# A change to a kernel

A Trainium2 kernel in Tile for eight cores. Each change is traced through the code before it is run; then its result is given, and at the end why.

## The inputs

From the reference program:

~~~python
kernel_name = 'mk_conv_preact_d2_conv_nchw32_r4_3a4aba'
~~~

The reference program's inputs, by name, type and shape, before any split over the cores:

~~~text
x: bfloat16 [8, 32, 128, 128]
L0_conv_weight: bfloat16 [32, 32, 3, 3]
L0_conv_bias: bfloat16 [32]
L1_conv_weight1: bfloat16 [32, 32, 36]
L1_conv_weight2: bfloat16 [32, 32, 36]
~~~

## The kernel

This version passes the check below.

~~~python
from contextlib import ExitStack
import numpy as np
from concourse import mybir
import concourse.bass as bass
from concourse.libnrt import PhysicalAddress, get_dma_mask_from_physical, logical_to_physical_core_id
A = mybir.AluOpType
AF = mybir.ActivationFunctionType
X = mybir.AxisListType.X
BF = mybir.dt.bfloat16
F32 = mybir.dt.float32
F16 = mybir.dt.float16
EPS = 1e-5
TAPS = [
    ((1, 1), [(0, 1.0)]),
    ((1, 2), [(15, 0.0317460335791111), (22, 0.9682539701461792)]),
    ((1, 0), [(18, 0.01587301678955555), (19, 0.01587301678955555), (25, 0.4841269850730896), (26, 0.4841269850730896)]),
    ((2, 1), [(16, 0.007936508394777775), (17, 0.02380952425301075), (23, 0.2420634925365448), (24, 0.726190447807312)]),
    ((0, 1), [(20, 0.02380952425301075), (21, 0.007936508394777775), (27, 0.726190447807312), (28, 0.2420634925365448)]),
]
def input_shard_spec():
    return {}
def _consts():
    k = np.arange(128)
    mg1 = (k[:, None] // 2 == k[None] // 2) / 16.0
    mg2 = ((k[:, None] % 32) // 2 == (k[None] % 32) // 2) / (64.0 * 512)
    mi2 = (k[:, None] % 32 == k[None] % 32) / (32.0 * 512)
    return np.concatenate([mg1, mg2, mi2], 1).astype(np.float32)
def kernel(tc, ins, outs):
    nc = tc.nc
    x, w0, b0, w1, w2 = (ins[k] for k in ("x", "L0_conv_weight", "L0_conv_bias", "L1_conv_weight1", "L1_conv_weight2"))
    o = outs[0]
    V, S, G, PE = nc.vector, nc.scalar, nc.gpsimd, nc.tensor
    ET = mybir.EngineType
    cn = nc.inline_tensor(_consts())
    with ExitStack() as es:
        sb = es.enter_context(tc.sbuf_pool(name="sb", bufs=1))
        tp = es.enter_context(tc.sbuf_pool(name="tp", bufs=2))
        t4 = es.enter_context(tc.sbuf_pool(name="t4", bufs=4))
        pc = es.enter_context(tc.tile_pool(name="pc", bufs=8, space=bass.MemoryType.PSUM))
        def T(shape, dt, name):
            return sb.tile(shape, dt, name=name)
        def bank():
            return pc.tile([128, 512], F32, name="pc")
        pid = nc.sync.partition_id()
        prev = (pid + 7) % 8
        nxt = (pid + 1) % 8
        es.enter_context(tc.manual_schedule(engines={ET.PE, ET.DVE, ET.Activation, ET.Pool, ET.SP}))
        al1 = T([128, 8, 2, 4], F32, "al1")
        alg = [T([128, 8, 4, 2], F32, f"alg{s}") for s in range(2)]
        ali = [T([128, 8, 4, 6], F32, f"ali{s}") for s in range(2)]
        alj = [T([128, 8, 4, 2], F32, f"alj{s}") for s in range(2)]
        rb = [T([128, 8, 4, 512], BF, f"rb{s}") for s in range(2)]
        ob = [T([128, 4, 512], BF, f"ob{s}") for s in range(2)]
        bufs = [al1[:]] + [t[:] for l in (alg, ali, alj, rb) for t in l]
        cc = es.enter_context(tc.collective(replica_groups=[list(range(8))], shared_outs=bufs, sems=35))
        sem = list(cc.sems)
        wn0 = T([32, 32, 9], BF, "wn0")
        wn = T([64, 32, 36], BF, "wn")
        bn = T([32, 1], BF, "bn")
        cst = T([128, 384], F32, "cst")
        S.dma_start(out=wn0[:], in_=w0.rearrange("o i a b -> o i (a b)"))
        S.dma_start(out=bn[:], in_=b0.rearrange("(o u) -> o u", u=1))
        S.dma_start(out=cst[:], in_=cn[:, :])
        mg1, mg2, mi2 = (cst[:, 128 * i:128 * i + 128] for i in range(3))
        xq = [T([128, 22, 128], BF, f"xq{s}") for s in range(2)]
        xr = [T([128, 4, 8, 128], BF, f"xr{s}") for s in range(2)]
        xvs = [x[4 * s:4 * s + 4].rearrange("b c h w -> (b c) h w") for s in range(2)]
        xps = [x[4 * s:4 * s + 4].rearrange("b c h w -> c b h w") for s in range(2)]
        for s in range(2):
            nc.sync.dma_start(out=xq[s][:, 3:19, :], in_=xvs[s][:, bass.ds(pid * 16, 16), :])
        for s in range(2):
            nc.sync.dma_start(out=xq[s][:, 0:3, :], in_=xvs[s][:, bass.ds(prev * 16 + 13, 3), :])
            nc.sync.dma_start(out=xq[s][:, 19:22, :], in_=xvs[s][:, bass.ds(nxt * 16, 3), :])
            if s == 0:
                nc.sync.dma_start(out=wn[0:32], in_=w1[:, :, :])
                nc.sync.dma_start(out=wn[32:64], in_=w2[:, :, :])
        def load_xr(after):
            for s in range(2):
                d, xp = xr[s], xps[s]
                for n, (dst, src) in enumerate((
                        (d[0:32, :, 2:8, :], xp[:, :, bass.ds(pid * 16, 6), :]),
                        (d[32:64], xp[:, :, bass.ds(pid * 16 + 2, 8), :]),
                        (d[64:96], xp[:, :, bass.ds(pid * 16 + 6, 8), :]),
                        (d[96:128, :, 0:6, :], xp[:, :, bass.ds(pid * 16 + 10, 6), :]),
                        (d[0:32, :, 0:2, :], xp[:, :, bass.ds(prev * 16 + 14, 2), :]),
                        (d[96:128, :, 6:8, :], xp[:, :, bass.ds(nxt * 16, 2), :]))):
                    i = nc.sync.dma_start(out=dst, in_=src)
                    if s == 0 and n == 0:
                        tc.add_manual_dep(i.ins, after.ins.name, mybir.DependencyInfo(mybir.DependencyClass.Sync, mybir.DependencyReason.DATA), reason="the small exchange goes ahead of these loads")
        epsb = T([128, 1], F32, "epsb")
        G.memset(epsb[:], EPS)
        warm = T([128, 1], F32, "warm")
        S.activation(warm[:], epsb[:], AF.Sqrt)
        ones = T([128, 128], F32, "ones")
        G.memset(ones[:], 1.0)
        ident = T([128, 128], F32, "ident")
        G.affine_select(out=ident[:], in_=ones[:], pattern=[[-1, 128]], base=0, channel_multiplier=1, compare_op=A.is_equal, fill=0.0)
        idb = T([128, 128], BF, "idb")
        G.tensor_copy(idb[:], ident[:])
        idh = T([32, 32], F16, "idh")
        G.tensor_copy(idh[:], ident[0:32, 0:32])
        sel = T([32, 4, 32], F32, "sel")
        G.tensor_copy(sel[:], ident[0:32, 0:32].unsqueeze(1).to_broadcast([32, 4, 32]))
        c1536 = T([128, 1], F32, "c1536")
        G.memset(c1536[:], 1536.0)
        zero = T([128, 64], F32, "zero")
        G.memset(zero[:], 0.0)
        Q = [T([128, 22, 130], F16, f"q{s}") for s in range(2)]
        Y = [T([128, 4, 8, 130], BF, f"y{s}") for s in range(2)]
        C1 = [T([128, 18, 130], BF, f"c1_{s}") for s in range(2)]
        RL = [T([128, 18, 130], BF, f"rl{s}") for s in range(2)]
        C2 = [T([128, 4, 512], BF, f"c2_{s}") for s in range(2)]
        for s in range(2):
            G.memset(Q[s][:, :, 0:130:129], 1536.0)
            G.memset(RL[s][:, :, 0:130:129], 0.0)
        sw1 = T([32, 1], F32, "sw1")
        V.tensor_reduce(out=sw1[:], in_=wn0[:].rearrange("p a b -> p (a b)"), axis=X, op=A.max, apply_absolute_value=True)
        dsw = T([32, 32], F32, "dsw")
        V.tensor_scalar(out=dsw[:], in0=ident[0:32, 0:32], scalar1=sw1[:], scalar2=None, op0=A.mult)
        psw = bank()
        PE.matmul(psw[:, 0:32], ones[0:32, :], dsw[:], start=True, stop=True)
        swb = T([128, 1], F32, "swb")
        V.reduce_max(out=swb[:], in_=psw[:, 0:32], axis=X)
        isw = T([128, 1], F32, "isw")
        V.reciprocal(out=isw[:], in_=swb[:])
        MAG = 12582912.0
        qf = T([32, 9, 32], F32, "qf")
        qn = T([32, 10, 32], F16, "qn")
        V.tensor_scalar(out=isw[:], in0=isw[:], scalar1=127.0, scalar2=None, op0=A.mult)
        V.tensor_scalar(out=qf[:], in0=wn0[:].rearrange("p i t -> p t i"), scalar1=isw[0:32, :], scalar2=MAG, op0=A.mult, op1=A.add)
        V.tensor_scalar(out=qf[:], in0=qf[:], scalar1=-MAG, scalar2=127.0, op0=A.add, op1=A.min)
        G.tensor_scalar(out=qn[:, 0:9, :], in0=qf[:], scalar1=-127.0, scalar2=None, op0=A.max)
        qs = T([32, 32], F32, "qs")
        V.tensor_reduce(out=qs[:], in_=qn[:, 0:9, :].rearrange("p t i -> p i t"), axis=X, op=A.add)
        V.tensor_scalar(out=qn[:, 9, :], in0=qs[:], scalar1=-1.0, scalar2=None, op0=A.mult)
        off = T([128, 512], F16, "off")
        G.memset(off[:], 1536.0)
        bnf = T([32, 1], F32, "bnf")
        G.tensor_copy(bnf[:], bn[:])
        pbq = bank()
        PE.matmul(pbq[:, 0:1], sel[:].rearrange("p g c -> p (g c)"), bnf[:], start=True, stop=True)
        bcor = T([128, 1], F32, "bcor")
        S.activation(bcor[:], pbq[:, 0:1], AF.Identity)
        pid_g = nc.gpsimd.partition_id()
        mtab = T([128, 2, 8], F32, "mtab")
        G.memset(mtab[:], 1.0)
        G.memset(mtab[:, 0, 0:1], 0.0)
        G.memset(mtab[:, 1, 7:8], 0.0)
        mk = T([128, 2], F32, "mk")
        G.tensor_copy(mk[:], mtab[:, :, bass.ds(pid_g, 1)].rearrange("p a u -> p (a u)"))
        cmk = T([128, 2], F32, "cmk")
        G.tensor_scalar(out=cmk[:], in0=mk[:], scalar1=-1.0, scalar2=1.0, op0=A.mult, op1=A.add)
        cmq = T([128, 2], F32, "cmq")
        G.tensor_scalar(out=cmq[:], in0=cmk[:], scalar1=1536.0, scalar2=None, op0=A.mult)
        st1 = T([128, 2, 4], F32, "st1")
        own = [xq[s][:, 3:19, :].rearrange("p h w -> p (h w)") for s in range(2)]
        for s in range(2):
            f = [tp.tile([128, 1024], BF, name=f"fold{k}") for k in range(2)]
            ops = (A.max, A.min)
            for k in range(2):
                V.tensor_tensor(out=f[k][:], in0=own[s][:, 0:1024], in1=own[s][:, 1024:2048], op=ops[k])
            n = 512
            while n >= 128:
                for k in range(2):
                    V.tensor_tensor(out=f[k][:, 0:n], in0=f[k][:, 0:n], in1=f[k][:, n:2 * n], op=ops[k])
                n //= 2
            V.tensor_reduce(out=st1[:, s, 2:3], in_=f[0][:, 0:128], axis=X, op=A.max)
            V.tensor_reduce(out=st1[:, s, 3:4], in_=f[1][:, 0:128], axis=X, op=A.min)
        V.tensor_scalar(out=st1[:, :, 3], in0=st1[:, :, 3], scalar1=-1.0, scalar2=None, op0=A.mult)
        WL0 = T([128, 10, 32], F16, "WL0")
        WL = [T([128, 5, 32], BF, f"WLd{i}") for i in range(2)]
        junk = T([128, 512], BF, "junk")
        G.memset(junk[:], 0.0)
        def warmup(p, n):
            for _ in range(n):
                PE.matmul(p[:], junk[:, 0:128], junk[:], start=True, stop=True)
        def spread(dst, src, row, e, taps):
            p0 = bank()
            for t in range(taps):
                for g in range(4):
                    PE.matmul(p0[32 * g:32 * g + 32, 32 * t:32 * t + 32], src[row:row + 32, t, :], e, start=True, stop=True)
            S.activation(dst[:].rearrange("p t o -> p (t o)"), p0[:, 0:32 * taps], AF.Identity)
        for s in range(2):
            pf = bank()
            for j in range(16):
                PE.matmul(pf[:, 0:128], own[s][:, 128 * j:128 * j + 128], idb[:], start=j == 0, stop=j == 15)
            jk = tp.tile([128, 2048], BF, name="jk")
            S.activation(jk[:], own[s], AF.Square, scale=float(1.0 / np.sqrt(2048.0)), accum_out=st1[:, s, 1:2])
            fs = tp.tile([128, 128], F32, name="fs")
            S.activation(fs[:], pf[:, 0:128], AF.Identity, scale=1.0 / 2048)
            pm1 = bank()
            PE.matmul(pm1[:, 0:1], fs[:], ones[:, 0:1], start=True, stop=True)
            S.activation(st1[:, s, 0:1], pm1[:, 0:1], AF.Identity)
            if s == 0:
                spread(WL0, qn, 0, idh[:], 10)
        def exch(al, st, k):
            cc.remote_dma_broadcast_einops(al, st, remote_sem=sem[k], repeat="R p f -> S p R f")
            cc.wait_inc(sem[k], 16, acquire=[al])
        def fl(ap):
            return ap.rearrange("p r a b -> p r (a b)")
        exch(fl(al1[:]), st1[:].rearrange("p s k -> p (s k)"), 0)
        acc = T([64, 5, 32], F32, "acc")
        kn = T([64, 5, 32], BF, "kn")
        for n in range(4):
            for t, (_, terms) in enumerate(TAPS):
                if n < len(terms):
                    k, c = terms[n]
                    dst = kn[:, t, :] if n == len(terms) - 1 else acc[:, t, :]
                    if n == 0:
                        V.tensor_scalar(out=dst, in0=wn[:, :, k], scalar1=c, scalar2=None, op0=A.mult)
                    else:
                        V.scalar_tensor_tensor(out=dst, in0=wn[:, :, k], scalar=c, in1=acc[:, t, :], op0=A.mult, op1=A.add)
        def moments(pref, mat, al):
            n, k = al.shape[2], al.shape[3]
            pg = bank()
            PE.matmul(pg[:, 0:8 * n * k], mat, al.rearrange("p r s k -> p (r s k)"), start=True, stop=True)
            mm = T([128, n, 2], F32, pref + "mm")
            V.tensor_reduce(out=mm[:], in_=pg[:, 0:8 * n * k].rearrange("p (r s k) -> p s k r", r=8, s=n)[:, :, 0:2, :], axis=X, op=A.add)
            nv = T([128, n], F32, pref + "nv")
            V.tensor_tensor(out=nv[:], in0=mm[:, :, 0], in1=mm[:, :, 0], op=A.mult)
            V.tensor_tensor(out=nv[:], in0=mm[:, :, 1], in1=nv[:], op=A.subtract)
            sd = T([128, n], F32, pref + "sd")
            S.activation(sd[:], nv[:], AF.Sqrt, bias=epsb[:])
            return mm, sd
        def recip(pref, sd, n):
            r = T([128, n], F32, pref + "r")
            V.reciprocal(out=r[:], in_=sd[:])
            return r
        mx = T([128, 2, 2], F32, "mx")
        mxi = V.tensor_reduce(out=mx[:], in_=al1[:, :, :, 2:4].rearrange("p r s k -> p s k r"), axis=X, op=A.max)
        load_xr(mxi)
        mm1, sd1 = moments("g1", mg1, al1[:])
        mean = mm1[:, :, 0]
        va = T([128, 2], F32, "va")
        vb = T([128, 2], F32, "vb")
        nm = T([128, 2], F32, "nm")
        V.tensor_tensor(out=va[:], in0=mx[:, :, 0], in1=mean, op=A.subtract)
        V.tensor_tensor(out=vb[:], in0=mx[:, :, 1], in1=mean, op=A.add)
        V.tensor_scalar(out=nm[:], in0=mean, scalar1=-1.0, scalar2=None, op0=A.mult)
        V.tensor_tensor(out=va[:], in0=va[:], in1=vb[:], op=A.max)
        r1 = recip("g1", sd1, 2)
        vm = T([128, 1], F32, "vm")
        V.tensor_tensor(out=va[:], in0=va[:], in1=r1[:], op=A.mult)
        V.tensor_tensor(out=vm[:], in0=va[:, 0:1], in1=va[:, 1:2], op=A.max)
        dg = T([128, 128], F32, "dg")
        V.tensor_scalar(out=dg[:], in0=ident[:], scalar1=vm[:], scalar2=None, op0=A.mult)
        pd = bank()
        PE.matmul(pd[:, 0:128], ones[:], dg[:], start=True, stop=True)
        sx = T([128, 1], F32, "sx")
        V.reduce_max(out=sx[:], in_=pd[:, 0:128], axis=X)
        isx = T([128, 1], F32, "isx")
        V.reciprocal(out=isx[:], in_=sx[:])
        qa = T([128, 2], F32, "qa")
        V.tensor_scalar(out=qa[:], in0=r1[:], scalar1=isx[:], scalar2=127.0, op0=A.mult, op1=A.mult)
        qb = T([128, 2], F32, "qb")
        for s in range(2):
            V.scalar_tensor_tensor(out=qb[:, s:s + 1], in0=nm[:, s:s + 1], scalar=qa[:, s:s + 1], in1=c1536[:], op0=A.mult, op1=A.add)
        sc = T([128, 1], F32, "sc")
        V.tensor_scalar(out=sc[:], in0=sx[:], scalar1=swb[:], scalar2=1.0 / 16129.0, op0=A.mult, op1=A.mult)
        for i in range(2):
            spread(WL[i], kn, 32 * i, idb[32 * i:32 * i + 32, 32 * i:32 * i + 32], 5)
        def quant(s):
            def p1(lo, hi, act):
                v, i = Q[s][:, lo:hi, 1:129], xq[s][:, lo:hi, :]
                if act:
                    S.activation(v, i, AF.Identity, scale=qa[:, s:s + 1], bias=qb[:, s:s + 1])
                else:
                    V.tensor_scalar(out=v, in0=i, scalar1=qa[:, s:s + 1], scalar2=qb[:, s:s + 1], op0=A.mult, op1=A.add)
            def p2(lo, hi):
                v = Q[s][:, lo:hi, 1:129]
                V.tensor_scalar(out=v, in0=v, scalar1=1663.0, scalar2=1409.0, op0=A.min, op1=A.max)
            def mask(lo, hi, e):
                v = Q[s][:, lo:hi, 1:129]
                V.tensor_scalar(out=v, in0=v, scalar1=mk[:, e:e + 1], scalar2=cmq[:, e:e + 1], op0=A.mult, op1=A.add)
            if s == 0:
                p1(14, 22, True)
                p1(0, 14, False)
                p2(0, 14)
                mask(0, 3, 0)
                p2(14, 22)
                mask(19, 22, 1)
            else:
                p1(0, 22, True)
                p2(0, 22)
                mask(0, 3, 0)
                mask(19, 22, 1)
        stg = [T([128, 4, 2], F32, f"stg{s}") for s in range(2)]
        def xbias(s, halo):
            for i in range(4):
                v = xr[s][:, i].rearrange("p (a two) w -> p a two w", two=2)[:, 0:4:3] if halo else xr[s][:, i, 2:6, :]
                G.tensor_scalar(out=v, in0=v, scalar1=bcor[:], scalar2=None, op0=A.add)
        def c0_mm(s, halo, warm=0):
            p = [bank() for _ in range(4)]
            warmup(p[0], warm)
            def taps(lo, hi):
                for t in range(lo, hi):
                    dy, dx = t // 3, t % 3
                    for i in range(4):
                        rows = slice(32 * i, 32 * i + 32)
                        for q in range(4):
                            b = 4 * q + dy
                            if t == 9:
                                rhs = off[rows, :]
                            elif halo:
                                rhs = Q[s][rows, b:b + 8, dx:dx + 128].rearrange("p (a two) w -> p a two w", two=2)[:, 0:4:3]
                            else:
                                rhs = Q[s][rows, b + 2:b + 6, dx:dx + 128]
                            PE.matmul(p[i][32 * q:32 * q + 32, :], WL0[rows, t, :], rhs, start=t == 0, stop=t == 9)
            return p, taps
        def c0_own(s, p, i):
            yo = Y[s][:, i, 2:6, 1:129]
            V.scalar_tensor_tensor(out=yo, in0=p[i][:].rearrange("p (a w) -> p a w", w=128), scalar=sc[:], in1=xr[s][:, i, 2:6, :],
                                   op0=A.mult, op1=A.add, accum_out=stg[s][:, i, 0:1])
            jk = t4.tile([128, 4, 128], BF, name="jk4")
            S.activation(jk[:], yo, AF.Square, accum_out=stg[s][:, i, 1:2])
        def c0_exch(s):
            exch(fl(alg[s][:]), stg[s][:].rearrange("p a b -> p (a b)"), 1 + s)
        def c0_halo(s, p):
            for i in range(4):
                for e in range(2):
                    V.scalar_tensor_tensor(out=Y[s][:, i, 6 * e:6 * e + 2, 1:129], in0=p[i][:, 256 * e:256 * e + 256].rearrange("p (a w) -> p a w", w=128),
                                           scalar=sc[:], in1=xr[s][:, i, 6 * e:6 * e + 2, :], op0=A.mult, op1=A.add)
            for e, row in ((0, 1), (1, 6)):
                g = slice(0, 32) if e == 0 else slice(96, 128)
                v = Y[s][g, :, row, 1:129]
                V.tensor_scalar(out=v, in0=v, scalar1=mk[g, e:e + 1], scalar2=None, op0=A.mult)
        W1s = [T([128, 4, 5, 32], BF, f"W1_{s}") for s in range(2)]
        mob = [T([128, 4, 2], BF, f"mob{s}") for s in range(2)]
        def gn2(s):
            mm, sd = moments(f"g2{s}", mg2, alg[s][:])
            G.tensor_tensor(out=Y[s][:, :, :, 0:130:129], in0=zero[:].rearrange("p (i a b) -> p i a b", i=4, b=2),
                            in1=mm[:, :, 0:1].unsqueeze(3).to_broadcast([128, 4, 8, 2]), op=A.add)
            for e in range(2):
                G.tensor_scalar(out=mob[s][:, :, e], in0=mm[:, :, 0], scalar1=cmk[:, e:e + 1], scalar2=None, op0=A.mult)
            r = recip(f"g2{s}", sd, 4)
            for i in range(4):
                if i < 2:
                    V.tensor_scalar(out=W1s[s][:, i], in0=WL[0][:], scalar1=r[:, i:i + 1], scalar2=None, op0=A.mult)
                else:
                    S.activation(W1s[s][:, i], WL[0][:], AF.Identity, scale=r[:, i:i + 1])
        def c1_own(s, warm=0):
            p = [bank() for _ in range(4)]
            warmup(p[0], warm)
            for t, ((dy, dx), _) in enumerate(TAPS):
                for q in range(4):
                    rows = slice(32 * q, 32 * q + 32)
                    for i in range(4):
                        last = t == 4 and q in (1, 2)
                        PE.matmul(p[q][32 * i:32 * i + 32, :], W1s[s][rows, i, t, :], Y[s][rows, i, 1 + dy:5 + dy, dx:dx + 128], start=t == 0, stop=last)
            for i in range(4):
                for q, t, e, c in ((0, 4, 0, 0), (3, 3, 1, 384)):
                    rows = slice(32 * q, 32 * q + 32)
                    PE.matmul(p[q][32 * i:32 * i + 32, c:c + 128], W1s[s][rows, i, t, :], mob[s][rows, i, e:e + 1].to_broadcast([32, 128]), start=False, stop=True)
            return p
        bsi = [T([128, 4, 6], F32, f"bsi{s}") for s in range(2)]
        def c1_post(s, p):
            for q in range(4):
                d = C1[s][:, 1 + 4 * q:5 + 4 * q, 1:129]
                S.activation(d, p[q][:].rearrange("p (a w) -> p a w", w=128), AF.Identity)
                V.bn_stats(out=bsi[s][:, q, :], in_=d)
            exch(fl(ali[s][:]), bsi[s][:].rearrange("p a b -> p (a b)"), 3 + s)
        def c1_halo(s):
            p = [bank() for _ in range(2)]
            for t, ((dy, dx), _) in enumerate(TAPS):
                for e, q, b in ((0, 0, 0), (1, 3, 5)):
                    rows = slice(32 * q, 32 * q + 32)
                    for i in range(4):
                        PE.matmul(p[e][32 * i:32 * i + 32, 0:128], W1s[s][rows, i, t, :], Y[s][rows, i, b + dy, dx:dx + 128], start=t == 0, stop=t == 4)
            for e in range(2):
                S.activation(C1[s][:, 17 * e, 1:129], p[e][:, 0:128], AF.Identity, scale=mk[:, e:e + 1])
        W2a = [T([128, 5, 32], BF, f"W2a{s}") for s in range(2)]
        W2b = [T([128, 5, 32], BF, f"W2b{s}") for s in range(2)]
        moi = [T([128, 2], BF, f"moi{s}") for s in range(2)]
        def in1(s):
            mv = T([128, 2], F32, f"imv{s}")
            V.bn_aggr(out=mv[:], in_=ali[s][:].rearrange("p r a b -> p (r a b)"))
            m = mv[:, 0:1]
            sd = T([128, 1], F32, f"isd{s}")
            S.activation(sd[:], mv[:, 1:2], AF.Sqrt, bias=epsb[:])
            G.tensor_scalar(out=C1[s][:, :, 0:130:129], in0=zero[:, 0:36].rearrange("p (a b) -> p a b", b=2), scalar1=m, scalar2=None, op0=A.add)
            G.tensor_scalar(out=moi[s][:], in0=cmk[:], scalar1=m, scalar2=None, op0=A.mult)
            nmk = T([128, 2], F32, f"nmk{s}")
            G.tensor_scalar(out=nmk[:], in0=mk[:], scalar1=m, scalar2=-1.0, op0=A.mult, op1=A.mult)
            V.tensor_scalar(out=RL[s][:, 1:17, 1:129], in0=C1[s][:, 1:17, 1:129], scalar1=m, scalar2=0.0, op0=A.subtract, op1=A.max)
            r = T([128, 1], F32, f"ir{s}")
            V.reciprocal(out=r[:], in_=sd[:])
            V.tensor_scalar(out=W2a[s][:], in0=WL[1][:], scalar1=r[:], scalar2=0.2, op0=A.mult, op1=A.mult)
            V.tensor_scalar(out=W2b[s][:], in0=WL[1][:], scalar1=r[:], scalar2=0.8, op0=A.mult, op1=A.mult)
            for e in range(2):
                V.tensor_scalar(out=RL[s][:, 17 * e, 1:129], in0=C1[s][:, 17 * e, 1:129], scalar1=nmk[:, e:e + 1], scalar2=0.0, op0=A.add, op1=A.max)
        stj = [T([128, 4, 2], F32, f"stj{s}") for s in range(2)]
        def c2_mm(s, warm=0):
            p = [bank() for _ in range(4)]
            warmup(p[0], warm)
            n = 0
            for src, w in ((C1[s], W2a[s]), (RL[s], W2b[s])):
                for t, ((dy, dx), _) in enumerate(TAPS):
                    for i in range(4):
                        rows = slice(32 * i, 32 * i + 32)
                        for q in range(4):
                            PE.matmul(p[i][32 * q:32 * q + 32, :], w[rows, t, :], src[rows, 4 * q + dy:4 * q + dy + 4, dx:dx + 128], start=n == 0, stop=n == 9 and q in (1, 2))
                    n += 1
            for i in range(4):
                rows = slice(32 * i, 32 * i + 32)
                for q, t, e, c in ((0, 4, 0, 0), (3, 3, 1, 384)):
                    PE.matmul(p[i][32 * q:32 * q + 32, c:c + 128], W2a[s][rows, t, :], moi[s][rows, e:e + 1].to_broadcast([32, 128]), start=False, stop=True)
            return p
        def c2_post(s, p):
            for i in range(4):
                S.activation(C2[s][:, i, :], p[i][:], AF.Identity, accum_out=stj[s][:, i, 0:1])
                jk = t4.tile([128, 512], BF, name="jk5")
                V.scalar_tensor_tensor(out=jk[:], in0=C2[s][:, i, :], scalar=1.0, in1=C2[s][:, i, :], op0=A.mult, op1=A.mult, accum_out=stj[s][:, i, 1:2])
            exch(fl(alj[s][:]), stj[s][:].rearrange("p a b -> p (a b)"), 5 + s)
        def in2(s):
            mm, sd = moments(f"i2{s}", mi2, alj[s][:])
            r = recip(f"i2{s}", sd, 4)
            ab = T([128, 3, 4], F32, f"jab{s}")
            V.tensor_scalar(out=ab[:, 0, :], in0=r[:], scalar1=0.8, scalar2=None, op0=A.mult)
            V.scalar_tensor_tensor(out=ab[:, 1, :], in0=mm[:, :, 0], scalar=-0.8, in1=r[:], op0=A.mult, op1=A.mult)
            V.tensor_scalar(out=ab[:, 2, :], in0=r[:], scalar1=0.2, scalar2=None, op0=A.mult)
            for i in range(4):
                rl = t4.tile([128, 512], BF, name="rl2")
                c = C2[s][:, i, :]
                c2 = t4.tile([128, 512], BF, name="c2n")
                S.activation(rl[:], c, AF.Relu, bias=ab[:, 1, i:i + 1], scale=ab[:, 0, i:i + 1])
                (G if i else V).tensor_scalar(out=c2[:], in0=c, scalar1=mm[:, i, 0:1], scalar2=ab[:, 2, i:i + 1], op0=A.subtract, op1=A.mult)
                c2v = c2[:].rearrange("p (a w) -> p a w", w=128)
                V.tensor_tensor(out=c2v, in0=c2v, in1=Y[s][:, i, 2:6, 1:129], op=A.add)
                V.tensor_tensor(out=ob[s][:, i, :], in0=c2[:], in1=rl[:], op=A.add)
        def gather(s):
            ov = o[4 * s:4 * s + 4].rearrange("i c (r q a) w -> r q c i (a w)", r=8, q=4)
            def store(src, r):
                for q in range(4):
                    nc.sync.dma_start(out=ov[r, q], in_=src[32 * q:32 * q + 32])
            for arm in tc.SwitchCoreId([ET.Pool, ET.SP]):
                lg = arm.logical
                r = lg % 8
                base = lg - r
                dphys = logical_to_physical_core_id(base, arm.node_id_4, trn_type="TRN2")
                pa = PhysicalAddress.from_phys(dphys)
                mask = get_dma_mask_from_physical(arm.pa.phys, dphys)
                if r == 0:
                    store(ob[s][:], 0)
                    for q in range(1, 8):
                        sp = logical_to_physical_core_id(base + q, arm.node_id_4, trn_type="TRN2")
                        tot = bin(get_dma_mask_from_physical(sp, dphys)).count("1")
                        cc.wait_inc(sem[7 + 7 * s + q - 1], tot, acquire=[rb[s][:, q]])
                        store(rb[s][:, q], q)
                else:
                    cc.remote_dma(rb[s][:, r].rearrange("p a b -> p (a b)"), ob[s][:].rearrange("p a b -> p (a b)"), remote_sem=sem[7 + 7 * s + r - 1], pid=pa.pnc, routing_id=pa.rid, dma_engine_mask=mask, local_sem=sem[21 + 7 * s + r - 1])
                    if s == 1:
                        for z in range(2):
                            cc.wait_inc(sem[21 + 7 * z + r - 1], bin(mask).count("1"), acquire_for_writing=[ob[z][:]], block_collective=True)
        quant(0)
        xbias(0, False)
        xbias(0, True)
        xbias(1, False)
        pa_, ta = c0_mm(0, False, warm=5)
        ta(0, 10)
        ph, th = c0_mm(0, True)
        th(0, 10)
        quant(1)
        for i in range(4):
            c0_own(0, pa_, i)
        c0_exch(0)
        xbias(1, True)
        pb_, tb = c0_mm(1, False)
        tb(0, 10)
        c0_halo(0, ph)
        gn2(0)
        pa1 = c1_own(0, warm=3)
        for i in range(3):
            c0_own(1, pb_, i)
        c1_post(0, pa1)
        c1_halo(0)
        c0_own(1, pb_, 3)
        c0_exch(1)
        pbh, tbh = c0_mm(1, True)
        tbh(0, 10)
        in1(0)
        gn2(1)
        pa2 = c2_mm(0)
        c0_halo(1, pbh)
        pb1 = c1_own(1)
        c2_post(0, pa2)
        c1_post(1, pb1)
        in2(0)
        gather(0)
        c1_halo(1)
        in1(1)
        pb2 = c2_mm(1, warm=3)
        c2_post(1, pb2)
        in2(1)
        gather(1)
~~~

## The check

Each version is built for the chip and then run in the instruction-level simulator with its race detector on. The run must end, and the outputs must be finite and agree with the reference within bounds. A version can fail by a data race, a semaphore race, a deadlock, NaN or inf, wrong values, a read of memory that it has not written, or a refusal by the build. The simulator fills memory that was never written with NaN and refuses most reads of bytes that still belong to an earlier tile. Tile gives a tile its slot at its first write; tiles of one tag take their slots in the order in which the code first writes them, while other ready work may be reordered; a deadlock over slots is found when the kernel is built.

## Change 1, to the kernel above

~~~diff
--- before.py
+++ after.py
@@ -36,11 +36,12 @@
         sb = es.enter_context(tc.sbuf_pool(name="sb", bufs=1))
         tp = es.enter_context(tc.sbuf_pool(name="tp", bufs=2))
         t4 = es.enter_context(tc.sbuf_pool(name="t4", bufs=4))
-        pc = es.enter_context(tc.tile_pool(name="pc", bufs=8, space=bass.MemoryType.PSUM))
+        px = es.enter_context(tc.tile_pool(name="px", bufs=4, space=bass.MemoryType.PSUM))
+        py = es.enter_context(tc.tile_pool(name="py", bufs=4, space=bass.MemoryType.PSUM))
         def T(shape, dt, name):
             return sb.tile(shape, dt, name=name)
-        def bank():
-            return pc.tile([128, 512], F32, name="pc")
+        def bank(pool=None):
+            return (pool or px).tile([128, 512], F32, name="px" if pool in (None, px) else "py")
         pid = nc.sync.partition_id()
         prev = (pid + 7) % 8
         nxt = (pid + 1) % 8
@@ -90,7 +91,7 @@
         epsb = T([128, 1], F32, "epsb")
         G.memset(epsb[:], EPS)
         warm = T([128, 1], F32, "warm")
-        S.activation(warm[:], epsb[:], AF.Sqrt)
+        S.activation(warm[:], epsb[:], AF.Abs_reciprocal_sqrt)
         ones = T([128, 128], F32, "ones")
         G.memset(ones[:], 1.0)
         ident = T([128, 128], F32, "ident")
@@ -129,7 +130,7 @@
         V.tensor_scalar(out=isw[:], in0=isw[:], scalar1=127.0, scalar2=None, op0=A.mult)
         V.tensor_scalar(out=qf[:], in0=wn0[:].rearrange("p i t -> p t i"), scalar1=isw[0:32, :], scalar2=MAG, op0=A.mult, op1=A.add)
         V.tensor_scalar(out=qf[:], in0=qf[:], scalar1=-MAG, scalar2=127.0, op0=A.add, op1=A.min)
-        G.tensor_scalar(out=qn[:, 0:9, :], in0=qf[:], scalar1=-127.0, scalar2=None, op0=A.max)
+        V.tensor_scalar(out=qn[:, 0:9, :], in0=qf[:], scalar1=-127.0, scalar2=None, op0=A.max)
         qs = T([32, 32], F32, "qs")
         V.tensor_reduce(out=qs[:], in_=qn[:, 0:9, :].rearrange("p t i -> p i t"), axis=X, op=A.add)
         V.tensor_scalar(out=qn[:, 9, :], in0=qs[:], scalar1=-1.0, scalar2=None, op0=A.mult)
@@ -150,22 +151,20 @@
         G.tensor_copy(mk[:], mtab[:, :, bass.ds(pid_g, 1)].rearrange("p a u -> p (a u)"))
         cmk = T([128, 2], F32, "cmk")
         G.tensor_scalar(out=cmk[:], in0=mk[:], scalar1=-1.0, scalar2=1.0, op0=A.mult, op1=A.add)
+        mkh = T([128, 2], F32, "mkh")
+        G.memset(mkh[:], 1.0)
+        G.tensor_copy(mkh[0:32, 0:1], mk[0:32, 0:1])
+        G.tensor_copy(mkh[96:128, 1:2], mk[96:128, 1:2])
+        bch = T([128, 2], F32, "bch")
+        G.tensor_scalar(out=bch[:], in0=mkh[:], scalar1=bcor[:], scalar2=0.0, op0=A.mult, op1=A.add)
         cmq = T([128, 2], F32, "cmq")
         G.tensor_scalar(out=cmq[:], in0=cmk[:], scalar1=1536.0, scalar2=None, op0=A.mult)
         st1 = T([128, 2, 4], F32, "st1")
         own = [xq[s][:, 3:19, :].rearrange("p h w -> p (h w)") for s in range(2)]
         for s in range(2):
-            f = [tp.tile([128, 1024], BF, name=f"fold{k}") for k in range(2)]
-            ops = (A.max, A.min)
-            for k in range(2):
-                V.tensor_tensor(out=f[k][:], in0=own[s][:, 0:1024], in1=own[s][:, 1024:2048], op=ops[k])
-            n = 512
-            while n >= 128:
-                for k in range(2):
-                    V.tensor_tensor(out=f[k][:, 0:n], in0=f[k][:, 0:n], in1=f[k][:, n:2 * n], op=ops[k])
-                n //= 2
-            V.tensor_reduce(out=st1[:, s, 2:3], in_=f[0][:, 0:128], axis=X, op=A.max)
-            V.tensor_reduce(out=st1[:, s, 3:4], in_=f[1][:, 0:128], axis=X, op=A.min)
+            for k, op in ((2, A.max), (3, A.min)):
+                jm = tp.tile([128, 2048], BF, name="jm")
+                V.tensor_scalar(out=jm[:], in0=own[s], scalar1=1.0, scalar2=None, op0=A.mult, op1=op, accum_out=st1[:, s, k:k + 1])
         V.tensor_scalar(out=st1[:, :, 3], in0=st1[:, :, 3], scalar1=-1.0, scalar2=None, op0=A.mult)
         WL0 = T([128, 10, 32], F16, "WL0")
         WL = [T([128, 5, 32], BF, f"WLd{i}") for i in range(2)]
@@ -180,19 +179,19 @@
                 for g in range(4):
                     PE.matmul(p0[32 * g:32 * g + 32, 32 * t:32 * t + 32], src[row:row + 32, t, :], e, start=True, stop=True)
             S.activation(dst[:].rearrange("p t o -> p (t o)"), p0[:, 0:32 * taps], AF.Identity)
-        for s in range(2):
-            pf = bank()
+        pf = bank()
+        for s in range(2):
             for j in range(16):
-                PE.matmul(pf[:, 0:128], own[s][:, 128 * j:128 * j + 128], idb[:], start=j == 0, stop=j == 15)
+                PE.matmul(pf[:, 128 * s:128 * s + 128], own[s][:, 128 * j:128 * j + 128], idb[:], start=j == 0, stop=j == 15)
             jk = tp.tile([128, 2048], BF, name="jk")
             S.activation(jk[:], own[s], AF.Square, scale=float(1.0 / np.sqrt(2048.0)), accum_out=st1[:, s, 1:2])
-            fs = tp.tile([128, 128], F32, name="fs")
-            S.activation(fs[:], pf[:, 0:128], AF.Identity, scale=1.0 / 2048)
-            pm1 = bank()
-            PE.matmul(pm1[:, 0:1], fs[:], ones[:, 0:1], start=True, stop=True)
-            S.activation(st1[:, s, 0:1], pm1[:, 0:1], AF.Identity)
-            if s == 0:
-                spread(WL0, qn, 0, idh[:], 10)
+        fs = T([128, 256], F32, "fs")
+        S.activation(fs[:], pf[:, 0:256], AF.Identity, scale=1.0 / 2048)
+        pm1 = bank()
+        for s in range(2):
+            PE.matmul(pm1[:, s:s + 1], fs[:, 128 * s:128 * s + 128], ones[:, 0:1], start=True, stop=True)
+        S.activation(st1[:, :, 0], pm1[:, 0:2], AF.Identity)
+        spread(WL0, qn, 0, idh[:], 10)
         def exch(al, st, k):
             cc.remote_dma_broadcast_einops(al, st, remote_sem=sem[k], repeat="R p f -> S p R f")
             cc.wait_inc(sem[k], 16, acquire=[al])
@@ -210,9 +209,11 @@
                         V.tensor_scalar(out=dst, in0=wn[:, :, k], scalar1=c, scalar2=None, op0=A.mult)
                     else:
                         V.scalar_tensor_tensor(out=dst, in0=wn[:, :, k], scalar=c, in1=acc[:, t, :], op0=A.mult, op1=A.add)
-        def moments(pref, mat, al):
+        for i in range(2):
+            spread(WL[i], kn, 32 * i, idb[32 * i:32 * i + 32, 32 * i:32 * i + 32], 5)
+        def moments(pref, mat, al, pool=None):
             n, k = al.shape[2], al.shape[3]
-            pg = bank()
+            pg = bank(pool)
             PE.matmul(pg[:, 0:8 * n * k], mat, al.rearrange("p r s k -> p (r s k)"), start=True, stop=True)
             mm = T([128, n, 2], F32, pref + "mm")
             V.tensor_reduce(out=mm[:], in_=pg[:, 0:8 * n * k].rearrange("p (r s k) -> p s k r", r=8, s=n)[:, :, 0:2, :], axis=X, op=A.add)
@@ -220,16 +221,17 @@
             V.tensor_tensor(out=nv[:], in0=mm[:, :, 0], in1=mm[:, :, 0], op=A.mult)
             V.tensor_tensor(out=nv[:], in0=mm[:, :, 1], in1=nv[:], op=A.subtract)
             sd = T([128, n], F32, pref + "sd")
-            S.activation(sd[:], nv[:], AF.Sqrt, bias=epsb[:])
+            S.activation(sd[:], nv[:], AF.Abs_reciprocal_sqrt, bias=epsb[:])
             return mm, sd
         def recip(pref, sd, n):
-            r = T([128, n], F32, pref + "r")
-            V.reciprocal(out=r[:], in_=sd[:])
-            return r
+            return sd
         mx = T([128, 2, 2], F32, "mx")
         mxi = V.tensor_reduce(out=mx[:], in_=al1[:, :, :, 2:4].rearrange("p r s k -> p s k r"), axis=X, op=A.max)
         load_xr(mxi)
+        pw = bank(py)
+        warmup(pw, 3)
         mm1, sd1 = moments("g1", mg1, al1[:])
+        warmup(pw, 5)
         mean = mm1[:, :, 0]
         va = T([128, 2], F32, "va")
         vb = T([128, 2], F32, "vb")
@@ -246,6 +248,7 @@
         V.tensor_scalar(out=dg[:], in0=ident[:], scalar1=vm[:], scalar2=None, op0=A.mult)
         pd = bank()
         PE.matmul(pd[:, 0:128], ones[:], dg[:], start=True, stop=True)
+        warmup(pw, 2)
         sx = T([128, 1], F32, "sx")
         V.reduce_max(out=sx[:], in_=pd[:, 0:128], axis=X)
         isx = T([128, 1], F32, "isx")
@@ -257,9 +260,11 @@
             V.scalar_tensor_tensor(out=qb[:, s:s + 1], in0=nm[:, s:s + 1], scalar=qa[:, s:s + 1], in1=c1536[:], op0=A.mult, op1=A.add)
         sc = T([128, 1], F32, "sc")
         V.tensor_scalar(out=sc[:], in0=sx[:], scalar1=swb[:], scalar2=1.0 / 16129.0, op0=A.mult, op1=A.mult)
-        for i in range(2):
-            spread(WL[i], kn, 32 * i, idb[32 * i:32 * i + 32, 32 * i:32 * i + 32], 5)
+        sch = T([128, 2], F32, "sch")
+        G.tensor_scalar(out=sch[:], in0=mkh[:], scalar1=sc[:], scalar2=0.0, op0=A.mult, op1=A.add)
         def quant(s):
+            z = s
+            s = z // 2
             def p1(lo, hi, act):
                 v, i = Q[s][:, lo:hi, 1:129], xq[s][:, lo:hi, :]
                 if act:
@@ -272,13 +277,19 @@
             def mask(lo, hi, e):
                 v = Q[s][:, lo:hi, 1:129]
                 V.tensor_scalar(out=v, in0=v, scalar1=mk[:, e:e + 1], scalar2=cmq[:, e:e + 1], op0=A.mult, op1=A.add)
-            if s == 0:
-                p1(14, 22, True)
-                p1(0, 14, False)
-                p2(0, 14)
-                mask(0, 3, 0)
-                p2(14, 22)
-                mask(19, 22, 1)
+            if z == 0:
+                p1(13, 20, True)
+                p1(2, 13, False)
+                p2(2, 13)
+                mask(2, 3, 0)
+                p2(13, 20)
+                mask(19, 20, 1)
+            elif z == 1:
+                for lo in (0, 20):
+                    p1(lo, lo + 2, True)
+                for lo, e in ((0, 0), (20, 1)):
+                    p2(lo, lo + 2)
+                    mask(lo, lo + 2, e)
             else:
                 p1(0, 22, True)
                 p2(0, 22)
@@ -286,14 +297,20 @@
                 mask(19, 22, 1)
         stg = [T([128, 4, 2], F32, f"stg{s}") for s in range(2)]
         def xbias(s, halo):
-            for i in range(4):
-                v = xr[s][:, i].rearrange("p (a two) w -> p a two w", two=2)[:, 0:4:3] if halo else xr[s][:, i, 2:6, :]
-                G.tensor_scalar(out=v, in0=v, scalar1=bcor[:], scalar2=None, op0=A.add)
-        def c0_mm(s, halo, warm=0):
-            p = [bank() for _ in range(4)]
+            if halo:
+                for e in range(2):
+                    v = xr[s][:, :, 6 * e:6 * e + 2, :]
+                    G.tensor_scalar(out=v, in0=v, scalar1=mkh[:, e:e + 1], scalar2=bch[:, e:e + 1], op0=A.mult, op1=A.add)
+            else:
+                for i in range(4):
+                    v = xr[s][:, i, 2:6, :]
+                    G.tensor_scalar(out=v, in0=v, scalar1=1.0, scalar2=bcor[:], op0=A.mult, op1=A.add)
+        def c0_mm(s, halo, pool, warm=0):
+            p = [bank(pool) for _ in range(4)]
             warmup(p[0], warm)
             def taps(lo, hi):
-                for t in range(lo, hi):
+                for n in range(lo, hi):
+                    t = (n + 9) % 10
                     dy, dx = t // 3, t % 3
                     for i in range(4):
                         rows = slice(32 * i, 32 * i + 32)
@@ -305,7 +322,7 @@
                                 rhs = Q[s][rows, b:b + 8, dx:dx + 128].rearrange("p (a two) w -> p a two w", two=2)[:, 0:4:3]
                             else:
                                 rhs = Q[s][rows, b + 2:b + 6, dx:dx + 128]
-                            PE.matmul(p[i][32 * q:32 * q + 32, :], WL0[rows, t, :], rhs, start=t == 0, stop=t == 9)
+                            PE.matmul(p[i][32 * q:32 * q + 32, :], WL0[rows, t, :], rhs, start=n == 0, stop=n == 9)
             return p, taps
         def c0_own(s, p, i):
             yo = Y[s][:, i, 2:6, 1:129]
@@ -318,28 +335,32 @@
         def c0_halo(s, p):
             for i in range(4):
                 for e in range(2):
-                    V.scalar_tensor_tensor(out=Y[s][:, i, 6 * e:6 * e + 2, 1:129], in0=p[i][:, 256 * e:256 * e + 256].rearrange("p (a w) -> p a w", w=128),
-                                           scalar=sc[:], in1=xr[s][:, i, 6 * e:6 * e + 2, :], op0=A.mult, op1=A.add)
-            for e, row in ((0, 1), (1, 6)):
-                g = slice(0, 32) if e == 0 else slice(96, 128)
-                v = Y[s][g, :, row, 1:129]
-                V.tensor_scalar(out=v, in0=v, scalar1=mk[g, e:e + 1], scalar2=None, op0=A.mult)
+                    pv = p[i][:, 256 * e:256 * e + 256].rearrange("p (a w) -> p a w", w=128)
+                    yv, xv = Y[s][:, i, 6 * e:6 * e + 2, 1:129], xr[s][:, i, 6 * e:6 * e + 2, :]
+                    if i < 2:
+                        V.scalar_tensor_tensor(out=yv, in0=pv, scalar=sch[:, e:e + 1], in1=xv, op0=A.mult, op1=A.add)
+                    else:
+                        S.activation(yv, pv, AF.Identity, scale=sch[:, e:e + 1])
+            for i in (2, 3):
+                for e in range(2):
+                    yv, xv = Y[s][:, i, 6 * e:6 * e + 2, 1:129], xr[s][:, i, 6 * e:6 * e + 2, :]
+                    (G if s else V).tensor_tensor(out=yv, in0=yv, in1=xv, op=A.add)
         W1s = [T([128, 4, 5, 32], BF, f"W1_{s}") for s in range(2)]
         mob = [T([128, 4, 2], BF, f"mob{s}") for s in range(2)]
         def gn2(s):
-            mm, sd = moments(f"g2{s}", mg2, alg[s][:])
+            mm, sd = moments(f"g2{s}", mg2, alg[s][:], px if s else py)
             G.tensor_tensor(out=Y[s][:, :, :, 0:130:129], in0=zero[:].rearrange("p (i a b) -> p i a b", i=4, b=2),
                             in1=mm[:, :, 0:1].unsqueeze(3).to_broadcast([128, 4, 8, 2]), op=A.add)
             for e in range(2):
-                G.tensor_scalar(out=mob[s][:, :, e], in0=mm[:, :, 0], scalar1=cmk[:, e:e + 1], scalar2=None, op0=A.mult)
+                G.tensor_scalar(out=mob[s][:, :, e], in0=mm[:, :, 0], scalar1=cmk[:, e:e + 1], scalar2=0.0, op0=A.mult, op1=A.add)
             r = recip(f"g2{s}", sd, 4)
             for i in range(4):
                 if i < 2:
                     V.tensor_scalar(out=W1s[s][:, i], in0=WL[0][:], scalar1=r[:, i:i + 1], scalar2=None, op0=A.mult)
                 else:
                     S.activation(W1s[s][:, i], WL[0][:], AF.Identity, scale=r[:, i:i + 1])
-        def c1_own(s, warm=0):
-            p = [bank() for _ in range(4)]
+        def c1_own(s, pool, warm=0):
+            p = [bank(pool) for _ in range(4)]
             warmup(p[0], warm)
             for t, ((dy, dx), _) in enumerate(TAPS):
                 for q in range(4):
@@ -354,13 +375,18 @@
             return p
         bsi = [T([128, 4, 6], F32, f"bsi{s}") for s in range(2)]
         def c1_post(s, p):
-            for q in range(4):
-                d = C1[s][:, 1 + 4 * q:5 + 4 * q, 1:129]
-                S.activation(d, p[q][:].rearrange("p (a w) -> p a w", w=128), AF.Identity)
-                V.bn_stats(out=bsi[s][:, q, :], in_=d)
+            def rows(q):
+                return C1[s][:, 1 + 4 * q:5 + 4 * q, 1:129]
+            for q in (0, 2, 1, 3):
+                if q == 1:
+                    V.bn_stats(out=bsi[s][:, 1, :], in_=p[1][:])
+                    V.bn_stats(out=bsi[s][:, 0, :], in_=rows(0))
+                    V.bn_stats(out=bsi[s][:, 2, :], in_=rows(2))
+                S.activation(rows(q), p[q][:].rearrange("p (a w) -> p a w", w=128), AF.Identity)
+            V.bn_stats(out=bsi[s][:, 3, :], in_=rows(3))
             exch(fl(ali[s][:]), bsi[s][:].rearrange("p a b -> p (a b)"), 3 + s)
-        def c1_halo(s):
-            p = [bank() for _ in range(2)]
+        def c1_halo(s, pool):
+            p = [bank(pool) for _ in range(2)]
             for t, ((dy, dx), _) in enumerate(TAPS):
                 for e, q, b in ((0, 0, 0), (1, 3, 5)):
                     rows = slice(32 * q, 32 * q + 32)
@@ -376,21 +402,20 @@
             V.bn_aggr(out=mv[:], in_=ali[s][:].rearrange("p r a b -> p (r a b)"))
             m = mv[:, 0:1]
             sd = T([128, 1], F32, f"isd{s}")
-            S.activation(sd[:], mv[:, 1:2], AF.Sqrt, bias=epsb[:])
-            G.tensor_scalar(out=C1[s][:, :, 0:130:129], in0=zero[:, 0:36].rearrange("p (a b) -> p a b", b=2), scalar1=m, scalar2=None, op0=A.add)
-            G.tensor_scalar(out=moi[s][:], in0=cmk[:], scalar1=m, scalar2=None, op0=A.mult)
+            S.activation(sd[:], mv[:, 1:2], AF.Abs_reciprocal_sqrt, bias=epsb[:])
+            G.tensor_scalar(out=C1[s][:, :, 0:130:129], in0=zero[:, 0:36].rearrange("p (a b) -> p a b", b=2), scalar1=1.0, scalar2=m, op0=A.mult, op1=A.add)
+            G.tensor_scalar(out=moi[s][:], in0=cmk[:], scalar1=m, scalar2=0.0, op0=A.mult, op1=A.add)
             nmk = T([128, 2], F32, f"nmk{s}")
             G.tensor_scalar(out=nmk[:], in0=mk[:], scalar1=m, scalar2=-1.0, op0=A.mult, op1=A.mult)
             V.tensor_scalar(out=RL[s][:, 1:17, 1:129], in0=C1[s][:, 1:17, 1:129], scalar1=m, scalar2=0.0, op0=A.subtract, op1=A.max)
-            r = T([128, 1], F32, f"ir{s}")
-            V.reciprocal(out=r[:], in_=sd[:])
+            r = sd
             V.tensor_scalar(out=W2a[s][:], in0=WL[1][:], scalar1=r[:], scalar2=0.2, op0=A.mult, op1=A.mult)
             V.tensor_scalar(out=W2b[s][:], in0=WL[1][:], scalar1=r[:], scalar2=0.8, op0=A.mult, op1=A.mult)
             for e in range(2):
                 V.tensor_scalar(out=RL[s][:, 17 * e, 1:129], in0=C1[s][:, 17 * e, 1:129], scalar1=nmk[:, e:e + 1], scalar2=0.0, op0=A.add, op1=A.max)
         stj = [T([128, 4, 2], F32, f"stj{s}") for s in range(2)]
-        def c2_mm(s, warm=0):
-            p = [bank() for _ in range(4)]
+        def c2_mm(s, pool, warm=0):
+            p = [bank(pool) for _ in range(4)]
             warmup(p[0], warm)
             n = 0
             for src, w in ((C1[s], W2a[s]), (RL[s], W2b[s])):
@@ -406,24 +431,26 @@
                     PE.matmul(p[i][32 * q:32 * q + 32, c:c + 128], W2a[s][rows, t, :], moi[s][rows, e:e + 1].to_broadcast([32, 128]), start=False, stop=True)
             return p
         def c2_post(s, p):
+            def sq(i, v):
+                jk = t4.tile([128, 512], BF, name="jk5")
+                V.scalar_tensor_tensor(out=jk[:], in0=v, scalar=1.0, in1=v, op0=A.mult, op1=A.mult, accum_out=stj[s][:, i, 1:2])
             for i in range(4):
                 S.activation(C2[s][:, i, :], p[i][:], AF.Identity, accum_out=stj[s][:, i, 0:1])
-                jk = t4.tile([128, 512], BF, name="jk5")
-                V.scalar_tensor_tensor(out=jk[:], in0=C2[s][:, i, :], scalar=1.0, in1=C2[s][:, i, :], op0=A.mult, op1=A.mult, accum_out=stj[s][:, i, 1:2])
+                sq(i, C2[s][:, i, :])
             exch(fl(alj[s][:]), stj[s][:].rearrange("p a b -> p (a b)"), 5 + s)
-        def in2(s):
-            mm, sd = moments(f"i2{s}", mi2, alj[s][:])
-            r = recip(f"i2{s}", sd, 4)
-            ab = T([128, 3, 4], F32, f"jab{s}")
+        def in2(s, pool):
+            mm, r = moments(f"i2{s}", mi2, alj[s][:], pool)
+            ab = T([128, 4, 4], F32, f"jab{s}")
+            V.scalar_tensor_tensor(out=ab[:, 1, :], in0=mm[:, :, 0], scalar=-0.8, in1=r[:], op0=A.mult, op1=A.mult)
             V.tensor_scalar(out=ab[:, 0, :], in0=r[:], scalar1=0.8, scalar2=None, op0=A.mult)
-            V.scalar_tensor_tensor(out=ab[:, 1, :], in0=mm[:, :, 0], scalar=-0.8, in1=r[:], op0=A.mult, op1=A.mult)
             V.tensor_scalar(out=ab[:, 2, :], in0=r[:], scalar1=0.2, scalar2=None, op0=A.mult)
+            V.tensor_scalar(out=ab[:, 3, :], in0=ab[:, 1, :], scalar1=0.25, scalar2=None, op0=A.mult)
             for i in range(4):
                 rl = t4.tile([128, 512], BF, name="rl2")
                 c = C2[s][:, i, :]
                 c2 = t4.tile([128, 512], BF, name="c2n")
                 S.activation(rl[:], c, AF.Relu, bias=ab[:, 1, i:i + 1], scale=ab[:, 0, i:i + 1])
-                (G if i else V).tensor_scalar(out=c2[:], in0=c, scalar1=mm[:, i, 0:1], scalar2=ab[:, 2, i:i + 1], op0=A.subtract, op1=A.mult)
+                (G if i else V).tensor_scalar(out=c2[:], in0=c, scalar1=ab[:, 2, i:i + 1], scalar2=ab[:, 3, i:i + 1], op0=A.mult, op1=A.add)
                 c2v = c2[:].rearrange("p (a w) -> p a w", w=128)
                 V.tensor_tensor(out=c2v, in0=c2v, in1=Y[s][:, i, 2:6, 1:129], op=A.add)
                 V.tensor_tensor(out=ob[s][:, i, :], in0=c2[:], in1=rl[:], op=A.add)
@@ -452,43 +479,46 @@
                         for z in range(2):
                             cc.wait_inc(sem[21 + 7 * z + r - 1], bin(mask).count("1"), acquire_for_writing=[ob[z][:]], block_collective=True)
         quant(0)
+        pa_, ta = c0_mm(0, False, px, warm=4)
+        ta(0, 10)
+        quant(1)
         xbias(0, False)
         xbias(0, True)
-        xbias(1, False)
-        pa_, ta = c0_mm(0, False, warm=5)
-        ta(0, 10)
-        ph, th = c0_mm(0, True)
+        ph, th = c0_mm(0, True, py)
         th(0, 10)
-        quant(1)
+        quant(2)
         for i in range(4):
             c0_own(0, pa_, i)
         c0_exch(0)
-        xbias(1, True)
-        pb_, tb = c0_mm(1, False)
-        tb(0, 10)
+        pb_, tb = c0_mm(1, False, px)
+        tb(0, 6)
         c0_halo(0, ph)
         gn2(0)
-        pa1 = c1_own(0, warm=3)
-        for i in range(3):
+        tb(6, 10)
+        pa1 = c1_own(0, py)
+        xbias(1, False)
+        for i in range(2):
             c0_own(1, pb_, i)
         c1_post(0, pa1)
-        c1_halo(0)
-        c0_own(1, pb_, 3)
+        c1_halo(0, py)
+        for i in range(2, 4):
+            c0_own(1, pb_, i)
         c0_exch(1)
-        pbh, tbh = c0_mm(1, True)
+        xbias(1, True)
+        pbh, tbh = c0_mm(1, True, px)
         tbh(0, 10)
         in1(0)
+        pa2 = c2_mm(0, py)
+        c0_halo(1, pbh)
         gn2(1)
-        pa2 = c2_mm(0)
-        c0_halo(1, pbh)
-        pb1 = c1_own(1)
         c2_post(0, pa2)
+        pb1 = c1_own(1, px)
+        in2(0, py)
         c1_post(1, pb1)
-        in2(0)
+        c1_halo(1, px)
         gather(0)
-        c1_halo(1)
         in1(1)
-        pb2 = c2_mm(1, warm=3)
+        pb2 = c2_mm(1, py, warm=3)
         c2_post(1, pb2)
-        in2(1)
+        in2(1, px)
         gather(1)
~~~

### Trace

**Step 1. The hunks in order.**
- PSUM pool `pc` (8 banks, one tag) becomes `px` and `py`, 4 banks and one tag each. `bank(pool)` picks one.
- The warm activation and all `Sqrt` become `Abs_reciprocal_sqrt`; `recip` returns its input.
- `qn[:, 0:9]` is written by VectorE instead of Pool.
- New `mkh` and `bch`, and later `sch`, each [128,2] F32.
- The fold min/max tree becomes two `tensor_scalar` with `accum_out`, tag `jm`.
- The mean code uses one `pf` bank with columns 128s, one `fs` and one `pm1`. `spread(WL0)` runs after both batches.
- `spread(WL[i])` moves ahead of `moments`; warmups write `pw` in `py`.
- `quant` takes 0, 1, 2. `xbias` multiplies halo rows by a mask.
- `c0_mm` rotates tap order. `c0_halo` splits over V, S and G.
- `c1_post` reorders and reads `p[1]` from VectorE. `in1` and `in2` use the reciprocal root directly.
- The driver order changes.

**Step 2. Are there eight banks, and can the slots deadlock?** 4 + 4 = 8 banks of 2 KiB fill PSUM exactly.
- px, early: psw 0, pbq 1, pf 2, pm1 3, WL0's p0 0, WL[0] 1, WL[1] 2, pg 3, pd 0, then pa_ takes 1, 2, 3, 0. Each earlier tile has its reader earlier in the code: psw `reduce_max`, pbq into bcor, pf into fs, pd into sx.
- py, early: pw 0, ph 1, 2, 3, 0. pw has no reader, and its last write is `warmup(pw, 2)`, earlier on PE.
- Middle: pb_ needs pa_, freed by the four `c0_own(0, pa_, i)` that precede it. gn2(0)'s pg in py needs ph[0], freed by `c0_halo(0, ph)` just before. pa1 needs the other ph banks and pg, which the moments reduce has read. c1_halo(0) needs two pa1 banks, read in `c1_post(0, pa1)` before it.
- Late: pbh (px) comes after all four c0_own(1). pa2 (py) comes after c1_halo(0)'s activations. gn2(1)'s pg (px) comes after c0_halo(1). pb1 comes after that. in2(0)'s pg (py) comes after c2_post(0). c1_halo(1) (px) comes after c1_post(1). pb2 (py) and in2(1) (px) follow their releases.

Every release precedes its reuse in code order, so no slot cycle exists.

**Step 3. Does an engine's program order close a cycle?** PE runs tb(0,6), gn2(0)'s matmul, tb(6,10), c1_own(0). The gn2 matmul waits for the exchange of stg0. That needs c0_own(0), which needs pa_ and xbias(0, ·), neither behind tb. V's c0_own(1) comes after gn2(0) and after the later taps. On every core exchange 5 (c2_post(0)) now precedes exchange 4 (c1_post(1)), but each `exch` has its own `sem[k]` and sends before it waits, and all cores share the order. in2(0) needs exchange 5 only. No cycle.

**Step 4. Does quant cover the rows read?** `s = z // 2` gives 0, 0, 1. Own rows read are b+2 to b+6 with b = 4q+dy: first 2..5 (q=0, dy=0), last 16..19 (q=3, dy=2). quant(0) writes 13:20 and 2:13, that is 2..19. Halo rows run from 0 to 12+2+7 = 21; quant(1) writes 0:2 and 20:22 before `c0_mm(0, True, py)`. Masks cover 2:3 plus 0:2, and 19:20 plus 20:22, the former 0:3 and 19:22. quant(2) takes the else branch on batch 1. Covered.

**Step 5. Tap rotation.** n=0 gives t=9 (`off`), n=1 gives t=0, n=9 gives t=8. start falls on n=0 and stop on n=9. For t=9, `off[rows, :]` is [32,512], the full bank width, so first_mm sets all columns of each quadrant. In tb(6,10) n=6 has start=False and continues the same banks; gn2's matmul starts in another bank. The sum is unchanged.

**Step 6. pf and pm1 share a bank between two groups.** Group s=0 finishes j=15 before s=1's start. That start clears bits, not data, as the Trainium skill's PSUM page states, and no later matmul adds to columns 0:128. The data survive until `fs`. pm1's two single matmuls are likewise safe. `st1[:, :, 0]` gets both means.

**Step 7. The min/max accumulators.** `op0=A.mult` by 1.0, then `op1` reduces into `st1[:, s, k]`: max to 2, min to 3, the same columns as before, F32. The negation follows. That op1 is the reducing operation matches its use here; the Trainium skill does not say what the builder does with `scalar2=None`. jm takes 2 × 4 KiB against the removed folds' 2 × 2 × 2 KiB, so SBUF hardly moves.

**Step 8. Halo mask algebra.** mkh is 1 except partitions 0:32 of column 0 and 96:128 of column 1; both copies come after the memset. Y = p·sc·mkh + x·mkh + bcor·mkh, the old value times the mask. Formerly only row 1 (group 0) and row 6 (group 3) were masked; now rows 0 and 7 are too. Those rows feed c1_halo, whose output on an edge core is already multiplied by `mk[:, e:e + 1]`. No difference. bcor comes from `S.activation(bcor[:], pbq...)` earlier.

For i in 2, 3, ScalarE writes yv, then G or V adds xv; G touches SBUF only. One extra bf16 rounding is small. xbias(1,False) precedes c0_own(1), and xbias(1,True) precedes c0_halo(1).

**Step 9. Two engines on p[1] in c1_post.** `V.bn_stats(out=bsi[s][:, 1, :], in_=p[1][:])` and the q=1 activation both read one bank. The PSUM page makes a read against a read a collision. Does anything order them? The same tile is accessed by two engines, and Tile serializes any same-bank pair of two engines within a tensor, so the activation waits for bn_stats. bn_stats waits on nothing from that activation. bsi columns 0, 1, 2, 3 are all written before the exchange; rows(0) and rows(2) follow their activations.

**Step 10. Reciprocal root.** 1/sqrt(|var + eps|) equals the old reciprocal of sd. `r1`, gn2's r and in1's `r = sd` use it once each. in2: ab[3] = 0.25·(−0.8·m·r) = −0.2·m·r, and c·0.2r + ab[3] equals (c − m)·0.2r. ab[1] and ab[3] are written before use. The Trainium skill notes accuracy issues for `Rsqrt`; it does not mention this function, which leaves some doubt over its support and precision.

**Step 11. Remaining moves.** kn is complete before `spread(WL[i])`. qn on VectorE reads qf on the same engine and Tile adds the wait. C1 columns 0 and 129 are written in in1 before c2_mm; c1_halo(s) precedes in1(s) for both batches. The gather code is untouched, and ob is written in in2 before it.

**Step 12. Weighing.** No fault was met. The riskiest new access is VectorE's PSUM read of `p[1]` beside ScalarE's, closed by Tile's ordering of same-bank pairs. What remains is the new activation function and the accumulate form of `tensor_scalar`. The forecast is a pass.

Verdict before the run: it passes the check (chance of passing: 83 in 100).

### Result

The version passed the check.

## Why change 1 passed

A near version deadlocked:

~~~text
concourse.bass_interp.DeadlockException: Deadlock detected!
Tile py_1551 (needed by I-1552, InstMatmult from kernel.py::217) is waiting for a slot of tag 'py' (without tag= or offset=, a tile's tag is its name) of pool 'py' (bufs=4); all of that tag's slots are held by py_1367, py_1368, py_1369, py_1370.
If the tiles on a line above must be live at the same time, raise bufs= for their tag or give some of them another tag.
Core 0, ins I-1554, InstTensorReduce from kernel.py::219 deadlocked waiting for instruction I-1552, InstMatmult from kernel.py::217 to complete in instruction I-1554
[cut]
~~~

From that version to this one (the hunks that bear on the fault; one other is left out):

~~~diff
--- before.py
+++ after.py
@@ -349,5 +349,5 @@
         mob = [T([128, 4, 2], BF, f"mob{s}") for s in range(2)]
         def gn2(s):
-            mm, sd = moments(f"g2{s}", mg2, alg[s][:], py)
+            mm, sd = moments(f"g2{s}", mg2, alg[s][:], px if s else py)
             G.tensor_tensor(out=Y[s][:, :, :, 0:130:129], in0=zero[:].rearrange("p (i a b) -> p i a b", i=4, b=2),
                             in1=mm[:, :, 0:1].unsqueeze(3).to_broadcast([128, 4, 8, 2]), op=A.add)
~~~

The tightest place is the bank for `gn2(1)`'s moments tile. The driver runs `pa2 = c2_mm(0, py)`, `c0_halo(1, pbh)`, `gn2(1)`, then `c2_post(0, pa2)`. At `gn2(1)` all four py banks hold `pa2`, whose only readers, the ScalarE activations in `c2_post(0, pa2)`, stand after it. The px banks hold `pbh`, whose readers in `c0_halo(1, pbh)` stand before it. `px if s else py` therefore takes a bank that earlier code frees. For `gn2(0)`, py is right: `c0_halo(0, ph)` has just read `ph`.

The near version passed `py` for both batches. Its message has tile py_1551 of I-1552, an InstMatmult, waiting while py_1367 to py_1370 hold every slot; these are likely the four `pa2` tiles. I-1554, the moments reduce, waits for that matmult. The `sd` activation depends on the reduce, and under `tc.manual_schedule` the `c2_post` activations that would free py are queued behind it on ScalarE, so the ring closes. The message and the slot settlement give the rule: with `bufs=4`, a fifth live tile of the tag waits for a release. It was found while building, so no program existed.

The trace in hindsight. Step 2 decided it: "gn2(1)'s pg (px) comes after c0_halo(1)" is the very release the near version lacked, though step 12 ranked the `p[1]` read as riskiest.

Step 3 is false in "now precedes exchange 4": the older driver already ran `c2_post(0, pa2)` before `c1_post(1, pb1)`. Step 10 is false in "use it once each": `r1` is read for `va` and `qa`, `in1`'s `r` for `W2a` and `W2b`, and `gn2`'s `r` in four slices. Neither alters the forecast.

The pass settles, for the build and simulator, the `Abs_reciprocal_sqrt` function and the accumulating `tensor_scalar`, which steps 7 and 10 left open. Their behaviour on a chip is not run.

To carry over. When one PSUM pool is split in two and phases are reordered under `tc.manual_schedule`, check at each new tile that, if all of its tag's slots in that pool are held, the last use of at least one of the tiles holding them stands earlier in the code.
